# A change to a kernel

A Trainium2 kernel in raw Bass. Each change is traced through the code before it is run; then its result is given, and at the end why.

## The inputs

From the reference program:

~~~python
kernel_name = 'mk_vit_tower_cls_d1_tok_img768_r4_37ea9d'
~~~

The reference program's inputs, by name, type and shape:

~~~text
x: float32 [8, 3, 128, 128]
cls_tok: float32 [1, 1, 192]
L0_tok_patch_w: float32 [192, 3, 16, 16]
L0_tok_patch_b: float32 [192]
L0_tok_ln_g: float32 [192]
L0_tok_ln_b: float32 [192]
L0_tok_qkv_w: float32 [192, 576]
L0_tok_qkv_b: float32 [576]
L0_tok_proj_w: float32 [192, 192]
L0_tok_proj_b: float32 [192]
L0_tok_ff1_w: float32 [192, 768]
L0_tok_ff1_b: float32 [768]
L0_tok_ff2_w: float32 [768, 192]
L0_tok_ff2_b: float32 [192]
L0_attn_qkv_w: float32 [576, 192]
L0_attn_proj_w: float32 [192, 192]
L0_attn_proj_b: float32 [192]
L0_attn_rand_matrix: float32 [12, 16, 32]
L0_ffn_norm1_w: float32 [192]
L0_ffn_norm1_b: float32 [192]
L0_ffn_qkv_w: float32 [576, 192]
L0_ffn_qkv_b: float32 [576]
L0_ffn_proj_w: float32 [192, 192]
L0_ffn_proj_b: float32 [192]
L0_ffn_norm2_w: float32 [192]
L0_ffn_norm2_b: float32 [192]
L0_ffn_w_gate: float32 [192, 8]
L0_ffn_W1: float32 [8, 192, 768]
L0_ffn_b1: float32 [8, 768]
L0_ffn_W2: float32 [8, 768, 192]
L0_ffn_b2: float32 [8, 192]
~~~

## The kernel

This version passes the check below. Parts that the changes do not touch are left out, as marked.

~~~python
from contextlib import ExitStack
import numpy as np
import concourse.bass as bass
from concourse import mybir
F32 = mybir.dt.float32
F32R = mybir.dt.float32r
ALU = mybir.AluOpType
ACT = mybir.ActivationFunctionType
AXX = mybir.AxisListType.X
IMAGES = 8
PATCHES = 64
TOKENS = PATCHES + 1
D = 192
CH = 96
KC = D // CH
HEADS = 12
HD = D // HEADS
PAD = 32
HPC = 128 // PAD
HC = HEADS // HPC
HQ = HEADS // KC
HIDDEN = 768
FC = HIDDEN // 128
EXPERTS = 8
GROUPS = 2
GI = IMAGES // GROUPS
ALL = IMAGES * TOKENS
# ... lines 28 to 30 left out
EPS = 1e-5
DENOM_EPS = 1e-12
FEATURES = 2 * HD
SCALE = float(HD) ** -0.5
COLS96 = ["patch_b", "tok_ln_g", "tok_ln_b", "tok_ff2_b", "tok_proj_b", "perf_proj_b",
          "n1_w", "n1_b", "ffn_proj_b", "n2_w", "n2_b", "cls", "tok_q_b", "tok_k_b", "ffn_q_b", "ffn_k_b"]
COLS128 = [("tok_ff1_b", FC), ("tok_v_b", HC), ("ffn_v_b", HC), ("b1", EXPERTS * FC),
           ("feat_add", 1), ("feat_mul", 1)]
def build_tower(nc, dram, out):
    ctx = ExitStack()
    with ctx:
        def sem(name):
            return ctx.enter_context(nc.semaphore(name))
# ... lines 44 to 54 left out
        earlier = own("earlier", [128, EXPERTS, EXPERTS])
        pos = own("pos", [CH, KC, PATCHES])
# ... lines 57 to 59 left out
        cols128 = own("cols128", [128, sum(w for _, w in COLS128)])
        w_gate = own("w_gate", [CH, KC, EXPERTS])
        b2 = own("b2", [EXPERTS, D])
        proj_b_eff = own("proj_b_eff", [CH, 2, KC])
        eps_col = own("eps_col", [CH, 1])
        eps_eps_col = own("eps_eps_col", [CH, 1])
        def vec(name, c=None):
            i = 2 * COLS96.index(name)
            return cols96[:, i:i + KC] if c is None else cols96[:, i + c:i + c + 1]
        def place128(name):
            return sum(w for _, w in COLS128[:[n for n, _ in COLS128].index(name)])
        def col(name, j):
            i = place128(name) + j
            return cols128[:, i:i + 1]
# ... lines 74 to 95 left out
        ff1_w = tok_place("ff1_w", [CH, KC, HIDDEN])
        ff2_w = tok_place("ff2_w", [128, FC, D])
        wq = {"tok": tok_place("tok_wq", [CH, KC, D])}
        wk = {"tok": tok_place("tok_wk", [CH, KC, D])}
        wv = {"tok": tok_place("tok_wv", [CH, KC, D])}
        wo = {"tok": tok_place("tok_wo", [128, HC, D])}
        for blk in ("perf", "ffn"):
            width = HC * 128 if blk == "perf" else D
            wq[blk] = own(f"{blk}_wq", [CH, KC, width])
            wk[blk] = own(f"{blk}_wk", [CH, KC, width])
            wv[blk] = own(f"{blk}_wv", [CH, KC, D])
            wo[blk] = own(f"{blk}_wo", [128, HC, D])
# ... lines 108 to 115 left out
        oT = place("oT", [128, HC, ALL], at_u + 4 * 3 * FC * ALL + 4 * HC * ALL)
        prob = place("prob", [TOKENS, HEADS, TOKENS], at_u)
        eprob = place("eprob", [TOKENS, HEADS, TOKENS], at_u + 3136)
        probT = place("probT", [TOKENS, HEADS, TOKENS], at_u + 6272)
# ... lines 120 to 127 left out
        vpad = own("vpad", [TOKENS, HEADS, PAD])
        rowmax = own("rowmax", [TOKENS, 2, HEADS])
        den = own("den", [128, HC, TOKENS])
        rden = own("rden", [128, HC, TOKENS])
        lden = own("lden", [128, HC, TOKENS])
        o_img = own("o_img", [128, HC, TOKENS])
# ... lines 134 to 151 left out
        cmp_gt = own("cmp_gt", [GATE_ROWS, GATE_TILES, EXPERTS, EXPERTS])
        cmp_eq = own("cmp_eq", [GATE_ROWS, GATE_TILES, EXPERTS, EXPERTS])
        rank = own("rank", [GATE_ROWS, GATE_TILES * EXPERTS])
        gsum = own("gsum", [GATE_ROWS, GATE_TILES])
        gates = own("gates", [GATE_ROWS, GATE_TILES, EXPERTS])
        ps = ctx.enter_context(nc.psum_tensor("ps", [128, 8, 512], F32))
# ... lines 158 to 170 stand in the diff
        tokx_ready = sem("tokx_ready")
        posb_ready = sem("posb_ready")
        id0_ready = sem("id0_ready")
        consts_set = sem("consts_set")
        ln_mean = sem("ln_mean")
        ln_xc = sem("ln_xc")
# ... lines 177 to 209 left out
        pbe_ready = sem("pbe_ready")
        pbe_done = sem("pbe_done")
# ... lines 212 to 218 left out
        kl_ready = sem("kl_ready")
        kf_done = sem("kf_done")
        kv_ready = sem("kv_ready")
        kv_taken = sem("kv_taken")
        clamp_done = sem("clamp_done")
        perf_vready = sem("perf_vready")
# ... lines 225 to 231 stand in the diff
        xl_ready = sem("xl_ready")
        gl_ready = sem("gl_ready")
        gchain = sem("gchain")
        gexp = sem("gexp")
        gt_ready = sem("gt_ready")
        gt_taken = sem("gt_taken")
# ... lines 238 to 257 left out
        block = ctx.enter_context(nc.Block())
        def cols(g, tokens):
            return slice(g * GI * tokens, (g + 1) * GI * tokens)
        def mean_bank(n, g):
            return 4 * (n % 2) + 2 * g
        def var_bank(n, g):
# ... lines 264 to 270 stand in the diff
            for i in range(PS):
                k = slice(2 * i, 2 * i + 2)
                sp.dma_start(patch_w[:, k], dram["patch_w"][:, k]).then_inc(loaded[f"patch_w{i}"], 16)
# ... lines 274 to 280 stand in the diff
                sp.wait_ge(w1_lo, u)
                sp.dma_start(w1f[:], row(dram["w1"])).then_inc(w1_loaded, 16)
            def second_weights(u, row):
                sp.wait_ge(w2_lo, u)
                sp.dma_start(w2f[:], row(dram["w2"])).then_inc(w2_loaded, 16)
            def next_gates(u, s):
                sp.dma_start(gate_b[s][:], gates_dram[bass.ds(u, 1), :].partition_broadcast(128)
# ... lines 288 to 294 left out
            with sp.Fori(0, (EXPERTS - 2) // 2) as i:
                for s in range(2):
                    u = 2 * i + (2 + s)
                    first_weights(u, lambda w: w[bass.ds(u, 1)].rearrange("o p k n -> (o p) k n"))
                    second_weights(u, lambda w: w[bass.ds(u, 1)].rearrange("o p k n -> (o p) k n"))
# ... lines 300 to 306 left out
        def _(pool):
            def copies(T, q_dst, q_src, x_src, q_read, x_read, before, rest):
                def one(b):
                    n = before + b
                    if not (isinstance(n, int) and n == 0):
                        pool.wait_ge(q_read, n)
                    nc.gpsimd.tensor_copy(q_dst[:, :, 0:T], q_src[:, :, bass.ds(b * T, T)]).then_inc(q_copied, 1)
                    if not (isinstance(n, int) and n == 0):
                        pool.wait_ge(x_read, n)
                    nc.gpsimd.tensor_copy(x_img[:, :, 0:T], x_src[:, :, bass.ds(b * T, T)]).then_inc(x_copied, 1)
# ... lines 317 to 320 left out
            def lo1(s, u):
                pool.wait_ge(w1_hi, u + 1)
                nc.gpsimd.tensor_tensor(w1l[s][:], w1f[:], w1h[s][:].bitcast(F32), ALU.subtract).then_inc(w1_lo, 1)
            def lo2(s, u):
                pool.wait_ge(w2_hi, u + 1)
                nc.gpsimd.tensor_tensor(w2l[s][:], w2f[:], w2h[s][:].bitcast(F32), ALU.subtract).then_inc(w2_lo, 1)
# ... lines 327 to 332 left out
            for g in range(GROUPS):
                c = cols(g, TOKENS)
                pool.wait_ge(ln_rstd, 2 * GROUPS + g + 1)
                nc.gpsimd.tensor_tensor(x2[:, :, c], xc[:, :, c],
                                        rstd[:, c].unsqueeze(1).to_broadcast([CH, KC, NG]),
                                        ALU.mult).then_inc(x2_ready, 1)
# ... lines 339 to 341 left out
            for g in range(GROUPS):
                c = cols(g, TOKENS)
                pool.wait_ge(xh_ready, g + 1)
                nc.gpsimd.tensor_tensor(xl[:, :, c], nrm[:, :, c], xh[:, :, c].bitcast(F32),
                                        ALU.subtract).then_inc(xl_ready, 1)
# ... lines 347 to 356 left out
        def _(act):
# ... lines 358 to 363 left out
            def twice_scale(n, T, g):
                c = cols(g, T)
                act.wait_ge(ln_var, GROUPS * n + g + 1)
                nc.scalar.activation(rstd2[:, c], ps[0:CH, var_bank(n, g), 0:GI * T], ACT.Ln,
                                     scale=1.0 + EPS, bias=eps_eps_col[:, 0:1]).then_inc(twice_log, 1)
                act.wait_ge(twice_log, g + 1)
                nc.scalar.activation(rstd2[:, c], rstd2[:, c], ACT.Exp, scale=-0.5).then_inc(twice_rstd, 1)
            def scale(n, T, g):
                c, v = cols(g, T), GROUPS * n + g + 1
                act.wait_ge(ln_var, v)
                nc.scalar.activation(rstd[:, c], ps[0:CH, var_bank(n, g), 0:GI * T], ACT.Ln,
                                     bias=eps_col[:, 0:1]).then_inc(ln_log, 1)
                act.wait_ge(ln_log, v)
                nc.scalar.activation(rstd[:, c], rstd[:, c], ACT.Exp, scale=-0.5).then_inc(ln_rstd, 1)
            def gelus(f):
                for g in range(GROUPS):
                    for m in range(FC):
                        t = (f * GROUPS + g) * FC + m
                        act.wait_ge(ff1_ready, t + 1)
                        nc.scalar.activation(hid[:, m, cols(g, PATCHES)], ps[:, FF1_0 + t % 4, 0:GI * PATCHES],
                                             ACT.Gelu_apprx_tanh, bias=col("tok_ff1_b", m)).then_inc(ff1_gelu, 1)
            def take_q(a, T, bias, tiles):
                for i in tiles:
# ... lines 387 to 389 left out
                    nc.scalar.activation(qS[:, c, cols(g, T)], ps[0:CH, Q0 + t % 2, 0:GI * T], ACT.Identity,
                                         bias=vec(bias, c)).then_inc(q_taken, 1)
            def attention(a, T):
                def exp(b):
                    n = IMAGES * a + b
                    act.wait_ge(sub_done, n + 1)
                    act.wait_ge(pt_ready, n)
                    nc.scalar.activation(eprob[0:T, :, 0:T], prob[0:T, :, 0:T], ACT.Exp,
                                         scale=SCALE).then_inc(exp_done, 1)
                def take_v(b):
                    n = IMAGES * a + b
                    act.wait_ge(v_ready, n + 1)
                    nc.scalar.copy(vpad[0:T, :, 0:HD],
                                   ps[0:T, VB, 0:D].rearrange("p (h d) -> p h d", d=HD)).then_inc(v_taken, 1)
                def take_pt(b):
                    n = IMAGES * a + b
                    act.wait_ge(pt_ready, n + 1)
                    half = HEADS // 2
                    for j in range(2):
                        last = nc.scalar.copy(
                            probT[0:T, half * j:half * (j + 1), 0:T],
                            ps[0:T, PT0 + j, 0:half * T].rearrange("p (h t) -> p h t", t=T))
                    last.then_inc(pt_taken, 1)
                def reciprocal(b):
                    n = IMAGES * a + b
                    act.wait_ge(den_ready, n + 1)
                    nc.scalar.activation(lden[:, :, 0:T], den[:, :, 0:T], ACT.Ln).then_inc(den_log, 1)
                    act.wait_ge(den_log, n + 1)
                    nc.scalar.activation(rden[:, :, 0:T], lden[:, :, 0:T], ACT.Exp,
                                         scale=-1.0).then_inc(rden_ready, 1)
                exp(0)
                take_v(0)
                take_pt(0)
                with act.Fori(1, IMAGES) as b:
                    exp(b)
                    reciprocal(b - 1)
                    take_v(b)
                    take_pt(b)
                reciprocal(IMAGES - 1)
# ... lines 429 to 432 left out
            for g in range(GROUPS):
                for m in range(KC):
                    act.wait_ge(patch_ready, 2 * g + m + 1)
                    last = nc.scalar.activation(tokx[:, m, cols(g, PATCHES)],
                                                ps[0:CH, PATCH0 + 2 * g + m, 0:GI * PATCHES],
                                                ACT.Identity, bias=vec("patch_b", m))
                last.then_inc(tokx_ready, 1)
            act.wait_ge(consts_set, 2)
            for g in range(GROUPS):
                squares(0, PATCHES, g)
                scale(0, PATCHES, g)
            act.wait_ge(loaded["cols128"], 16)
# ... lines 445 to 447 left out
            attention(0, PATCHES)
# ... lines 449 to 452 left out
            def feature_input(t):
# ... lines 454 to 456 left out
                nc.scalar.activation(flin[:, t % 2, :], ps[:, t % 4, 0:NG], ACT.Identity,
                                     scale=col("feat_mul", 0), bias=col("feat_add", 0)).then_inc(f_lin, 1)
            squares(1, TOKENS, 0)
            scale(1, TOKENS, 0)
# ... lines 461 to 463 left out
            scale(1, TOKENS, 1)
            for t in range(2, 2 * GROUPS * HC):
                feature_input(t)
            for g in range(GROUPS):
                for c in range(HC):
                    t = HC * g + c
                    act.wait_ge(qf_ready, t + 1)
                    nc.scalar.activation(qT[:, c, cols(g, TOKENS)], ps[:, 4 + t % 2, 0:NG],
                                         ACT.Exp).then_inc(qf_done, 1)
            def take_kv(b):
                act.wait_ge(kv_ready, b + 1)
                for j in range(HPC):
                    r = slice(PAD * j, PAD * (j + 1))
                    last = nc.scalar.activation(
                        kvbd[r, :, r], ps[r, KVB, 0:HC * 128].rearrange("p (c n) -> p c n", c=HC)[:, :, r],
                        ACT.Copy, scale=1.0 / FEATURES)
                last.then_inc(kv_taken, 1)
            def key_features(b, half):
                act.wait_ge(kl_ready, b + 1)
                nc.scalar.activation(kfeat[:, half], ps[0:TOKENS, KLB[half], 0:HC * 128],
                                     ACT.Exp).then_inc(kf_done, 1)
            def take_values(b):
                act.wait_ge(perf_vready, b + 1)
                if not (isinstance(b, int) and b == 0):
                    act.wait_ge(kv_ready, b)
                nc.scalar.copy(vpad[:, :, 0:HD],
                               ps[0:TOKENS, PVB, 0:D].rearrange("p (h d) -> p h d", d=HD)
                               ).then_inc(perf_vtaken, 1)
            def take_out(n):
                act.wait_ge(perf_oready, n)
                if not (isinstance(n, int) and n == 1):
# ... lines 495 to 506 stand in the diff
            perf_step(1, 0)
            perf_step(2, 1)
            with act.Fori(3, IMAGES - 1, 2) as b:
                perf_step(b, 0)
# ... lines 511 to 517 stand in the diff
            squares(2, TOKENS, 1)
            take_q(1, TOKENS, "ffn_q_b", [0])
            twice_scale(2, TOKENS, 1)
            scale(2, TOKENS, 1)
            take_q(1, TOKENS, "ffn_q_b", range(1, GROUPS * KC))
            attention(1, TOKENS)
            for g in range(GROUPS):
                squares(3, TOKENS, g)
                scale(3, TOKENS, g)
            act.wait_ge(gchain, 8)
            nc.scalar.activation(gates[:], logit[:], ACT.Exp).then_inc(gexp, 1)
# ... lines 529 to 538 left out
            def gelu(u, m):
# ... lines 540 to 542 left out
                nc.scalar.activation(hg[:, m, :].rearrange("p (g t) -> p g t", g=GROUPS), ps[:, p:p + 2, 0:NG],
                                     ACT.Gelu, bias=cols128[:, bass.ds(place128("b1") + t, 1)]).then_inc(e1_gelu, 1)
# ... lines 545 to 563 left out
        def _(dve):
            def centre_tokens(n, T, src, g):
# ... lines 566 to 568 left out
                nc.vector.tensor_tensor(xc[:, :, c], src[:, :, c], mean, ALU.subtract).then_inc(ln_xc, 1)
            def scale_tokens(n, T, g, dst=z, by=rstd, ready=ln_rstd, turn=None):
# ... lines 571 to 573 left out
                nc.vector.tensor_tensor(dst[:, :, c], xc[:, :, c], by[:, c].unsqueeze(1).to_broadcast(
                    [CH, KC, GI * T]), ALU.mult).then_inc(ln_z, 1)
            def affine(n, g, w, b, dst, done):
                dve.wait_ge(ln_z, GROUPS * n + g + 1)
                for c in range(KC):
                    last = nc.vector.tensor_scalar(dst[:, c, cols(g, TOKENS)], z[:, c, cols(g, TOKENS)],
                                                   vec(w, c), vec(b, c), ALU.mult, ALU.add)
                last.then_inc(done, 1)
            def take_k(a, T, bias, tiles):
                for i in tiles:
                    g, c = divmod(i, KC)
                    t = a * GROUPS * KC + i
                    dve.wait_ge(k_ready, t + 1)
                    nc.vector.scalar_tensor_tensor(
                        kbd[:, c, :, cols(g, T)],
                        ps[0:CH, K0 + t % 2, 0:GI * T].unsqueeze(1).to_broadcast([CH, HQ, GI * T]),
                        vec(bias, c),
# ... lines 591 to 597 stand in the diff
                    sc = ps[0:T, 2 * half:2 * half + KC, 0:HQ * T].rearrange("p c (h t) -> p c h t", t=T)
                    nc.vector.tensor_reduce(rowmax[0:T, half].rearrange("p (c h) -> p c h", c=KC), sc,
                                            AXX, ALU.max).then_inc(max_ready, 1)
                    dve.wait_ge(max_ready, n + 1)
                    if not (isinstance(n, int) and n == 0):
                        dve.wait_ge(exp_done, n)
                    m = rowmax[0:T, half].rearrange("p (c h) -> p c h", c=KC).unsqueeze(3).to_broadcast(
                        [T, KC, HQ, T])
                    nc.vector.tensor_tensor(
                        prob[0:T, :, 0:T].rearrange("p (c h) t -> p c h t", c=KC), sc, m,
                        ALU.subtract).then_inc(sub_done, 1)
                def normalise(n1):
                    dve.wait_ge(consts_set, 4)
                    dve.wait_ge(o_ready, n1)
                    o = ps[:, OB, 0:HC * T].rearrange("p (c t) -> p c t", t=T)
                    nc.vector.stream_shuffle(den[:, :, 0:T], o, shuffle).then_inc(den_ready, 1)
                    dve.wait_ge(rden_ready, n1)
# ... lines 615 to 621 stand in the diff
                    normalise(n)
                    centre(n + 2, 1)
                    normalise(n + 1)
                normalise(first + IMAGES - 1)
                between()
                normalise(first + IMAGES)
            def take_proj(p, T, g, m, fn):
                dve.wait_ge(proj_ready, 4 * p + 2 * g + m + 1)
# ... lines 630 to 638 stand in the diff
            nc.vector.memset(ones_row[:], 1.0).then_inc(consts_set, 1)
            nc.vector.memset(kvbd[:], 0.0).then_inc(consts_set, 1)
            dve.wait_ge(loaded["pos"], 16)
            dve.wait_ge(loaded["cols96"], 16)
            for c in range(KC):
                last = nc.vector.tensor_scalar(pos_b[:, c, :], pos[:, c, :], vec("tok_ln_b", c), None, ALU.add)
            last.then_inc(posb_ready, 1)
            def positioned(g):
                c = cols(g, PATCHES)
                dve.wait_ge(ln_z, g + 1)
                for k in range(KC):
                    last = nc.vector.scalar_tensor_tensor(
                        id0[:, k, c].rearrange("p (b t) -> p b t", t=PATCHES),
                        z[:, k, c].rearrange("p (b t) -> p b t", t=PATCHES), vec("tok_ln_g", k),
                        pos_b[:, k, :].unsqueeze(1).to_broadcast([CH, GI, PATCHES]), ALU.mult, ALU.add)
                last.then_inc(id0_ready, 1)
            centre_tokens(0, PATCHES, tokx, 0)
            scale_tokens(0, PATCHES, 0)
            dve.wait_ge(posb_ready, 1)
            positioned(0)
# ... lines 659 to 664 stand in the diff
            for g in range(GROUPS):
                for m in range(KC):
                    take_ff2(0, g, m, lambda g, m, c, p: nc.vector.tensor_scalar(
                        ffo[:, m, c], p, vec("tok_ff2_b", m), None, ALU.add))
            dve.wait_ge(loaded["headmask"], 16)
            take_k(0, PATCHES, "tok_k_b", range(GROUPS * KC))
            def take_tok_proj(g, m):
                take_proj(0, PATCHES, g, m, lambda m, c, p: nc.vector.scalar_tensor_tensor(
                    x1[:, m, c], p, proj_b_eff[:, 0, m:m + 1], id0[:, m, c], ALU.add, ALU.add))
# ... lines 674 to 680 stand in the diff
            nc.vector.tensor_copy(h_img[:, :, :, 0],
                                  vec("cls").unsqueeze(2).to_broadcast([CH, KC, IMAGES])).then_inc(cls_set, 1)
            def take_tokens(g, m):
                take_ff2(1, g, m, lambda g, m, c, p: nc.vector.scalar_tensor_tensor(
                    h_img[:, m, GI * g:GI * (g + 1), 1:TOKENS], p.rearrange("p (b t) -> p b t", t=PATCHES),
                    vec("tok_ff2_b", m), x1[:, m, c].rearrange("p (b t) -> p b t", t=PATCHES),
                    ALU.add, ALU.add))
            def feature(t):
# ... lines 689 to 691 left out
                nc.vector.tensor_tensor(dst[:, c % HC, cols(g, TOKENS)], flin[:, t % 2, :],
                                        ps[:, t % 4, 0:NG], ALU.mult).then_inc(f_done, 1)
            first_half(take_tokens)
# ... lines 695 to 702 left out
            scale_tokens(1, TOKENS, 1, nrm)
            for t in range(2, 2 * GROUPS * HC):
                feature(t)
            def normalise(n):
                dve.wait_ge(consts_set, 4)
                dve.wait_ge(perf_otaken, n)
# ... lines 709 to 719 stand in the diff
            with dve.Fori(1, IMAGES) as n:
                normalise(n)
            first_half(take_perf_proj)
            normalise(IMAGES)
            def scale_twice(g):
                scale_tokens(2, TOKENS, g, z, rstd2, twice_rstd, g + 1)
# ... lines 726 to 730 left out
            centre_tokens(2, TOKENS, h, 1)
            take_k(1, TOKENS, "ffn_k_b", [0])
            scale_twice(1)
            take_k(1, TOKENS, "ffn_k_b", range(1, GROUPS * KC))
            def take_ffn_proj(g, m):
                if g == m == 0:
# ... lines 737 to 743 stand in the diff
            for g in range(GROUPS):
                scale_tokens(3, TOKENS, g)
                affine(3, g, "n2_w", "n2_b", nrm, aff)
                affine(3, g, "n2_w", "n2_b", xh, xh_ready)
                if g == 0:
                    centre_tokens(3, TOKENS, xp, 1)
# ... lines 750 to 757 left out
            dve.wait_ge(loaded["earlier"], 16)
# ... lines 759 to 763 left out
            step(nc.vector.tensor_tensor(cmp_eq[:], cmp_eq[:],
                                         earlier[0:GATE_ROWS].unsqueeze(1).to_broadcast([GATE_ROWS, TT, EE, EE]),
                                         ALU.mult))
# ... lines 767 to 769 left out
            step(nc.vector.tensor_tensor(logit[:], logit[:],
                                         gsum[:].unsqueeze(2).to_broadcast([GATE_ROWS, TT, EE]), ALU.subtract))
            step(nc.vector.tensor_scalar(rank[:], rank[:], 2.0, None, ALU.is_lt))
            dve.wait_ge(gexp, 1)
            step(nc.vector.tensor_tensor(gates[:], gates[:], rank[:].rearrange("p (t e) -> p t e", e=EE), ALU.mult))
            step(nc.vector.tensor_reduce(gsum[:], gates[:], AXX, ALU.add))
            step(nc.vector.reciprocal(gsum[:], gsum[:]))
            step(nc.vector.tensor_tensor(gates[:], gates[:],
                                         gsum[:].unsqueeze(2).to_broadcast([GATE_ROWS, TT, EE]), ALU.mult))
# ... lines 779 to 785 left out
            def gate(t, m, s):
                dve.wait_ge(e1_gelu, t + 1)
                nc.vector.tensor_tensor(gh[m % 2][:], hg[:, m, :], gate_b[s][:], ALU.mult).then_inc(gated, 1)
            def iteration(u, s, turn, last=False):
                for m in range(FC):
                    t = FC * u + m
                    if not (isinstance(t, int) and t == 0):
# ... lines 793 to 799 left out
                    nc.vector.tensor_tensor(hl[:, m, :], gh[m % 2][:], hh[:, m, :].bitcast(F32),
                                            ALU.subtract).then_inc(h_lo, 1)
# ... lines 802 to 816 left out
        def _(pe):
            def product(dst, pairs):
                for i, (lhsT, rhs) in enumerate(pairs):
                    last = nc.tensor.matmul(dst, lhsT, rhs, start=i == 0, stop=i == len(pairs) - 1)
                return last
            def means(n, T, src, g):
                product(ps[0:CH, mean_bank(n, g), 0:GI * T],
                        [(mean_w[:], src[:, k, cols(g, T)]) for k in range(KC)]).then_inc(ln_mean, 1)
            def variances(n, T, g):
                pe.wait_ge(ln_sq, GROUPS * n + g + 1)
                product(ps[0:CH, var_bank(n, g), 0:GI * T],
# ... lines 828 to 843 left out
                means(n, T, src, 1)
                if filler:
                    filler()
                variances(n, T, 1)
            def feed_forward(f, src, wait_src):
                for g in range(GROUPS):
# ... lines 850 to 855 stand in the diff
                                [(ff1_w[:, k, m * 128:(m + 1) * 128], src[:, k, cols(g, PATCHES)])
                                 for k in range(KC)]).then_inc(ff1_ready, 1)
            def ff2_tile(f, g, m):
                pe.wait_ge(ff1_gelu, (f * GROUPS + g + 1) * FC)
                product(ps[0:CH, 2 * g + m, 0:GI * PATCHES],
                        [(ff2_w[:, k, m * CH:(m + 1) * CH], hid[:, k, cols(g, PATCHES)])
                         for k in range(FC)]).then_inc(ff2_ready, 1)
            def queries_keys(a, blk, T, src, tiles):
                for i in tiles:
                    g, c = divmod(i, KC)
                    t = a * GROUPS * KC + i
                    if i >= 2:
                        pe.wait_ge(q_taken, t - 1)
                        pe.wait_ge(k_taken, t - 1)
                    for w, bank, done in ((wq, Q0 + t % 2, q_ready), (wk, K0 + t % 2, k_ready)):
# ... lines 871 to 882 stand in the diff
                    if not (isinstance(n, int) and n < first + 2):
                        pe.wait_ge(sub_done, n - 1)
                    for c in range(KC):
                        last = nc.tensor.matmul(
                            ps[0:T, 2 * half + c, 0:HQ * T].rearrange("p (h t) -> p h t", t=T),
                            q_img[0:CH, c, 0:T], kbd[:, c, :, bass.ds((n - first) * T, T)],
                            start=True, stop=True)
                    last.then_inc(s_ready, 1)
                def vals(n):
                    pe.wait_ge(x_copied, n + IMAGES * (k - a) + 1)
                    if not (isinstance(n, int) and n == 0):
                        pe.wait_ge(v_taken, n)
                    product(ps[0:T, VB, 0:D],
                            [(x_img[:, c, 0:T], wv[blk][:, c, :]) for c in range(KC)]).then_inc(v_ready, 1)
                def transposes(n):
                    have("ident")
                    pe.wait_ge(exp_done, n + 1)
                    if not (isinstance(n, int) and n == 0):
                        pe.wait_ge(pt_taken, n)
                    for i in range(HEADS):
                        j, o = divmod(i, HEADS // 2)
                        last = nc.tensor.transpose(ps[0:T, PT0 + j, o * T:(o + 1) * T], eprob[0:T, i, 0:T],
                                                   ident[0:T, 0:T])
                    last.then_inc(pt_ready, 1)
                def output_free(n1):
                    if not (isinstance(n1, int) and n1 == 1):
                        pe.wait_ge(o_done, n1 - 1)
                def weigh(n1):
                    pe.wait_ge(consts_set, 1)
                    pe.wait_ge(pt_taken, n1)
                    pe.wait_ge(v_taken, n1)
                    for i in range(HEADS):
                        c, j = divmod(i, HPC)
                        last = nc.tensor.matmul(ps[PAD * j:PAD * (j + 1), OB, c * T:(c + 1) * T],
                                                vpad[0:T, i, :], probT[0:T, i, 0:T], start=True, stop=True)
# ... lines 918 to 920 left out
                        scores(n + 1, half)
                    output_free(n)
                    vals(n)
                    weigh(n)
                    transposes(n)
# ... lines 926 to 936 stand in the diff
                    step(n + 1, 0)
                step(first + IMAGES - 2, 1)
                step(first + IMAGES - 1, 0, last=True)
                pe.wait_ge(o_done, first + GI)
                project(k, blk, T, 0, 0)
                project(k, blk, T, 0, 1)
                output_free(first + IMAGES)
                weigh(first + IMAGES)
            def project(p, blk, T, g, m):
                product(ps[0:CH, proj_bank(p, g, m), 0:GI * T],
                        [(wo[blk][:, c, m * CH:(m + 1) * CH], oT[:, c, cols(g, T)])
                         for c in range(HC)]).then_inc(proj_ready, 1)
            def have(*names):
                for name in names:
                    pe.wait_ge(loaded[name], 16)
            def patch_sums(g, m, ks):
                for k in ks:
                    last = nc.tensor.matmul(ps[0:CH, PATCH0 + 2 * g + m, 0:GI * PATCHES],
                                            patch_w[:, k, m * CH:(m + 1) * CH],
                                            patches[:, k, cols(g, PATCHES)], start=k == 0, stop=k == FC - 1)
                return last
            def last_patch_sums(g, m):
                patch_sums(g, m, range(FC - 2, FC)).then_inc(patch_ready, 1)
            for i in range(PS):
                have(f"patch_w{i}", f"patches{i}")
                if i < PS - 1:
                    for g in range(GROUPS):
                        for m in range(KC):
                            patch_sums(g, m, range(2 * i, 2 * i + 2))
            last_patch_sums(0, 0)
# ... lines 967 to 972 stand in the diff
                for m in range(KC):
                    ff2_tile(0, g, m)
            have("tok_wq", "tok_wk", "tok_wv", "tok_wo", "ident", "cols128")
# ... lines 976 to 982 stand in the diff
            feed_forward(1, x1, lambda g: pe.wait_ge(proj_taken, 2 * (g + 1)))
            ff2_tile(1, 0, 0)
            ff2_tile(1, 0, 1)
            have("perf_wq", "perf_wk", "rand_w", "perf_wv", "perf_wo")
            def feature_product(t):
# ... lines 988 to 992 left out
                product(ps[:, t % 4, 0:NG], [(w[:, k, o:o + 128], nrm[:, k, cols(g, TOKENS)])
# ... lines 994 to 1005 left out
            for g in range(GROUPS):
                pe.wait_ge(f_done, 2 * HC * g + HC)
                for c in range(HC):
# ... lines 1009 to 1011 left out
                    product(ps[:, 4 + t % 2, 0:NG],
                            [(rand_w[:, c, :], fq[:, c, cols(g, TOKENS)])]).then_inc(qf_ready, 1)
            def key_logits(b, half):
                pe.wait_ge(q_copied, IMAGES + b + 1)
                if not (isinstance(b, int) and b < 2):
# ... lines 1017 to 1021 left out
            def perf_values(b):
                pe.wait_ge(x_copied, IMAGES + b + 1)
                if not (isinstance(b, int) and b == 0):
                    pe.wait_ge(perf_vtaken, b)
                product(ps[0:TOKENS, PVB, 0:D],
                        [(x_img[:, c], wv["perf"][:, c, :]) for c in range(KC)]).then_inc(perf_vready, 1)
            def keys_values(b, half):
                pe.wait_ge(kf_done, b + 1)
                pe.wait_ge(perf_vtaken, b + 1)
                for c in range(HC):
                    last = nc.tensor.matmul(ps[:, KVB, c * 128:(c + 1) * 128],
                                            kfeat[:, half, c * 128:(c + 1) * 128],
                                            vpad[:, c * HPC:(c + 1) * HPC, :], start=True, stop=True)
                last.then_inc(kv_ready, 1)
            def perf_out(n):
                pe.wait_ge(kv_taken, n)
                if not (isinstance(n, int) and n == 1):
                    pe.wait_ge(perf_otaken, n - 1)
                for c in range(HC):
                    last = nc.tensor.matmul(ps[:, POB, c * TOKENS:(c + 1) * TOKENS], kvbd[:, c, :],
                                            qT[:, c, bass.ds((n - 1) * TOKENS, TOKENS)],
# ... lines 1043 to 1047 left out
            def perf_step(b, half, last=False):
# ... lines 1049 to 1051 left out
                if not (isinstance(b, int) and b == 0):
# ... lines 1053 to 1062 left out
            pe.wait_ge(perf_odone, GI)
# ... lines 1064 to 1066 left out
            have("ffn_wq", "ffn_wk", "ffn_wv", "ffn_wo", "w_gate", "b2")
            def first_queries_keys():
                pe.wait_ge(aff, 1)
                queries_keys(1, "ffn", TOKENS, nrm, [0])
            def last_perf_proj(g, m):
                pe.wait_ge(perf_odone, IMAGES)
                project(1, "perf", TOKENS, g, m)
            then_layernorm(2, TOKENS, h, last_perf_proj, proj_taken, (6, 8), early=True,
                           filler=first_queries_keys)
# ... lines 1076 to 1082 stand in the diff
                                   [(nrm[:, k, t * GATE_ROWS:(t + 1) * GATE_ROWS], w_gate[:, k, :])
                                    for k in range(KC)])
                return last
            def first_logits():
                pe.wait_ge(aff, GROUPS + 1)
                logits(range(NG // GATE_ROWS))
            def last_ffn_proj(g, m):
                pe.wait_ge(o_done, 2 * IMAGES)
                project(2, "ffn", TOKENS, g, m)
# ... lines 1092 to 1107 left out
            def second_biases():
                pe.wait_ge(g0_taken, GROUPS)
                for g in range(GROUPS):
                    for m in range(KC):
                        nc.tensor.matmul(ps[0:CH, 4 + 2 * g + m, 0:NG], b2[:, m * CH:(m + 1) * CH],
                                         gates_T[:, cols(g, TOKENS)], start=True, stop=False)
            def first_layer(u, s, m):
                t = FC * u + m
                if not (isinstance(t, int) and t < 2):
# ... lines 1117 to 1119 left out
                for g in range(GROUPS):
                    c = cols(g, TOKENS)
                    last = product(ps[:, p + g, 0:NG],
# ... lines 1123 to 1140 left out
            def iteration(u, s):
                pe.wait_ge(w1_lo, u + 1)
                for m in range(FC):
                    first_layer(u, s, m)
                    if m == 0:
                        if not isinstance(u, int):
                            second_layer(u - 2, s, FC - 1)
                        continue
                    if m == 1:
                        pe.wait_ge(w2_lo, u)
                        if isinstance(u, int):
# ... lines 1152 to 1177 left out
def layout(a):
    def rows(w, part):
        return w.reshape(-1, part, w.shape[-1]).transpose(1, 0, 2)
    def twice(w):
        w = w.reshape(D, HEADS, HD)
        return rows(np.concatenate([w, w], axis=2).reshape(D, HEADS * PAD), CH)
    def pad_rows(w):
        out = np.zeros((HEADS, PAD, D), np.float32)
        out[:, :HD] = w.reshape(HEADS, HD, D)
        return rows(out.reshape(HEADS * PAD, D), 128)
    def pad_vec(v):
        out = np.zeros((HEADS, PAD), np.float32)
        out[:, :HD] = v.reshape(HEADS, HD)
# ... lines 1191 to 1195 left out
    o["ff1_w"] = rows(a["L0_tok_ff1_w"], CH)
    o["ff2_w"] = rows(a["L0_tok_ff2_w"], 128)
    for blk, w, p in (("tok", a["L0_tok_qkv_w"], a["L0_tok_proj_w"]),
                      ("perf", a["L0_attn_qkv_w"].T, a["L0_attn_proj_w"].T),
                      ("ffn", a["L0_ffn_qkv_w"].T, a["L0_ffn_proj_w"].T)):
        cut = twice if blk == "perf" else (lambda m: rows(m, CH))
        o[f"{blk}_wq"] = cut(w[:, 0:D])
        o[f"{blk}_wk"] = cut(w[:, D:2 * D])
        o[f"{blk}_wv"] = rows(w[:, 2 * D:3 * D], CH)
        o[f"{blk}_wo"] = pad_rows(p)
    r = np.zeros((HC, HPC, PAD, HPC, FEATURES), np.float32)
    for i in range(HEADS):
        c, j = divmod(i, HPC)
# ... lines 1209 to 1211 left out
    o["w_gate"] = rows(a["L0_ffn_w_gate"], CH)
    o["b2"] = a["L0_ffn_b2"]
    o["w1"] = a["L0_ffn_W1"].reshape(EXPERTS, KC, CH, HIDDEN).transpose(0, 2, 1, 3)
    o["w2"] = a["L0_ffn_W2"].reshape(EXPERTS, FC, 128, D).transpose(0, 2, 1, 3)
    v96 = {"patch_b": a["L0_tok_patch_b"], "tok_ln_g": a["L0_tok_ln_g"], "tok_ln_b": a["L0_tok_ln_b"],
           "tok_ff2_b": a["L0_tok_ff2_b"], "tok_proj_b": a["L0_tok_proj_b"],
           "perf_proj_b": a["L0_attn_proj_b"], "n1_w": a["L0_ffn_norm1_w"], "n1_b": a["L0_ffn_norm1_b"],
           "ffn_proj_b": a["L0_ffn_proj_b"], "n2_w": a["L0_ffn_norm2_w"], "n2_b": a["L0_ffn_norm2_b"],
           "cls": a["cls_tok"]}
    for blk, bias in (("tok", a["L0_tok_qkv_b"]), ("ffn", a["L0_ffn_qkv_b"])):
        v96[f"{blk}_q_b"], v96[f"{blk}_k_b"] = bias[0:D], bias[D:2 * D]
    o["cols96"] = np.concatenate([v96[n].reshape(KC, CH).T for n in COLS96], axis=1)
    upper = (np.arange(128) % PAD >= HD)[:, None]
# ... lines 1225 to 1228 left out
    for blk, bias in (("tok", a["L0_tok_qkv_b"]), ("ffn", a["L0_ffn_qkv_b"])):
        v128[f"{blk}_v_b"] = pad_vec(bias[2 * D:])
    o["cols128"] = np.concatenate([v128[n] for n, _ in COLS128], axis=1)
# ... lines 1232 to 1235 left out
    o["earlier"] = np.broadcast_to((e[None, :] < e[:, None]).astype(np.float32), (128, EXPERTS, EXPERTS))
    o["pos"] = rows(positions().T, CH)
# ... lines 1238 to 1251 left out
~~~

## The check

Each version is built for the chip and then run in the instruction-level simulator with its race detector on. The run must end, and the outputs must be finite and agree with the reference within bounds. A version can fail by a data race, a semaphore race, a deadlock, NaN or inf, wrong values, a read of memory that it has not written, or a refusal by the build. The simulator fills memory that was never written with NaN and refuses most reads of bytes that still belong to an earlier tile.

## Change 1, to the kernel above

~~~diff
--- before.py
+++ after.py
@@ -158,13 +158,14 @@
         gates_dram = nc.dram_tensor("gates_by_expert", [EXPERTS, ALL], F32, kind="Internal").ap()
         PS = FC // 2
         loads = [("cols96", cols96), ("mean_w", mean_w),
-                 ("pos", pos), ("ff1_w", ff1_w), ("cols128", cols128), ("ff2_w", ff2_w),
+                 ("pos", pos), ("ff1_w", ff1_w), ("cols128", cols128), ("tok_wo", wo["tok"]),
+                 ("ffn_wo", wo["ffn"]), ("ff2_w", ff2_w),
                  ("tok_wq", wq["tok"]), ("tok_wk", wk["tok"]), ("headmask", headmask), ("ident", ident),
-                 ("tok_wv", wv["tok"]), ("tok_wo", wo["tok"]),
+                 ("tok_wv", wv["tok"]),
                  ("perf_wq", wq["perf"]), ("perf_wk", wk["perf"]), ("rand_w", rand_w),
                  ("perf_wv", wv["perf"]), ("perf_wo", wo["perf"]),
                  ("ffn_wq", wq["ffn"]), ("ffn_wk", wk["ffn"]), ("ffn_wv", wv["ffn"]),
-                 ("ffn_wo", wo["ffn"]), ("w_gate", w_gate), ("earlier", earlier), ("b2", b2)]
+                 ("w_gate", w_gate), ("earlier", earlier), ("b2", b2)]
         loaded = {name: sem(f"loaded_{name}") for name, _ in loads}
         loaded |= {f"{name}{i}": sem(f"loaded_{name}{i}") for name in ("patch_w", "patches") for i in range(PS)}
         patch_ready = sem("patch_ready")
@@ -225,7 +226,10 @@
         perf_vtaken = sem("perf_vtaken")
         perf_oready = sem("perf_oready")
         perf_den = sem("perf_den")
+        perf_log = sem("perf_log")
         perf_rden = sem("perf_rden")
+        perf_prod = sem("perf_prod")
+        perf_better = sem("perf_better")
         perf_otaken = sem("perf_otaken")
         perf_odone = sem("perf_odone")
         xh_ready = sem("xh_ready")
@@ -264,7 +268,7 @@
             return 4 * (n % 2) + 2 * g + 1
         def proj_bank(p, g, m):
             return 4 * (p % 2) + 2 * g + m
-        PATCH0, FF1_0, Q0, K0, PT0, VB, OB = 4, 4, 4, 6, 4, 6, 7
+        PATCH0, FF1_0, BIAS, Q0, K0, PT0, VB, OB = 4, 4, 7, 4, 6, 4, 6, 7
         KLB, PVB, KVB, POB = (0, 7), 1, 2, 3
         @block.sync
         def _(sp):
@@ -274,7 +278,7 @@
                 sp.dma_start(patches[:, k], dram["patches"][:, k]).then_inc(loaded[f"patches{i}"], 16)
             for name, dst in loads:
                 sp.dma_start(dst[:], dram[name]).then_inc(loaded[name], 16)
-                if name == "tok_wo":
+                if name == "tok_wv":
                     sp.dma_start(w1f[:], dram["w1"][0]).then_inc(w1_loaded, 16)
                     sp.dma_start(w2f[:], dram["w2"][0]).then_inc(w2_loaded, 16)
             def first_weights(u, row):
@@ -495,12 +499,19 @@
                     act.wait_ge(perf_odone, n - 1)
                 nc.scalar.copy(o_img[:], ps[:, POB, 0:HC * TOKENS].rearrange("p (c t) -> p c t", t=TOKENS)
                                ).then_inc(perf_otaken, 1)
+            def sums_reciprocal(n):
+                act.wait_ge(clamp_done, n)
+                nc.scalar.activation(rden[:], lden[:], ACT.Ln).then_inc(perf_log, 1)
+                act.wait_ge(perf_log, n)
+                nc.scalar.activation(rden[:], rden[:], ACT.Exp, scale=-1.0).then_inc(perf_rden, 1)
             def perf_step(b, half):
                 key_features(b + 1, half)
                 if not (isinstance(b, int) and b == 0):
                     take_out(b)
                 take_values(b + 1)
                 take_kv(b)
+                if not (isinstance(b, int) and b == 0):
+                    sums_reciprocal(b)
             key_features(0, 0)
             take_values(0)
             perf_step(0, 1)
@@ -511,7 +522,9 @@
                 perf_step(b + 1, 1)
             take_out(IMAGES - 1)
             take_kv(IMAGES - 1)
+            sums_reciprocal(IMAGES - 1)
             take_out(IMAGES)
+            sums_reciprocal(IMAGES)
             squares(2, TOKENS, 0)
             twice_scale(2, TOKENS, 0)
             scale(2, TOKENS, 0)
@@ -591,7 +604,7 @@
                         headmask[:].unsqueeze(2).to_broadcast([CH, HQ, GI * T]),
                         ALU.add, ALU.mult).then_inc(k_taken, 1)
             shuffle = [HD + i % HD for i in range(PAD)]
-            def attention(a, T, bias, between):
+            def attention(a, T, between):
                 first = IMAGES * a
                 def centre(n, half):
                     dve.wait_ge(s_ready, n + 1)
@@ -615,7 +628,6 @@
                     nc.vector.tensor_tensor(oT[:, :, bass.ds((n1 - first - 1) * T, T)], o, rden[:, :, 0:T],
                                             ALU.mult).then_inc(o_done, 1)
                 centre(first, 0)
-                bias()
                 centre(first + 1, 1)
                 with dve.Fori(first + 1, first + IMAGES - 1, 2) as n:
                     centre(n + 1, 0)
@@ -630,9 +642,8 @@
                 fn(m, cols(g, T), ps[0:CH, proj_bank(p, g, m), 0:GI * T]).then_inc(proj_taken, 1)
             def proj_bias(i, name):
                 dve.wait_ge(pbe_ready, i + 1)
-                nc.vector.tensor_tensor(proj_b_eff[:, i, :], ps[0:CH, OB, 0:KC], vec(name),
+                nc.vector.tensor_tensor(proj_b_eff[:, i, :], ps[0:CH, BIAS, KC * i:KC * (i + 1)], vec(name),
                                         ALU.add).then_inc(pbe_done, 1)
-                dve.wait_ge(pbe_done, i + 1)
             nc.vector.memset(vpad[:], 1.0).then_inc(consts_set, 1)
             nc.vector.memset(eps_eps_col[:], EPS * EPS)
             nc.vector.memset(eps_col[:], EPS).then_inc(consts_set, 1)
@@ -659,6 +670,8 @@
             centre_tokens(0, PATCHES, tokx, 1)
             scale_tokens(0, PATCHES, 1)
             positioned(1)
+            proj_bias(0, "tok_proj_b")
+            proj_bias(1, "ffn_proj_b")
             def take_ff2(f, g, m, fn):
                 dve.wait_ge(ff2_ready, 4 * f + 2 * g + m + 1)
                 fn(g, m, cols(g, PATCHES), ps[0:CH, 2 * g + m, 0:GI * PATCHES]).then_inc(ff2_taken, 1)
@@ -674,7 +687,8 @@
             def first_half(take):
                 take(0, 0)
                 take(0, 1)
-            attention(0, PATCHES, lambda: proj_bias(0, "tok_proj_b"), lambda: first_half(take_tok_proj))
+            dve.wait_ge(pbe_done, 2)
+            attention(0, PATCHES, lambda: first_half(take_tok_proj))
             take_tok_proj(1, 0)
             take_tok_proj(1, 1)
             h_img = h[:].rearrange("p k (b t) -> p k b t", t=TOKENS)
@@ -709,11 +723,14 @@
                 nc.vector.stream_shuffle(den[:], o_img[:], shuffle).then_inc(perf_den, 1)
                 dve.wait_ge(perf_den, n)
                 nc.vector.tensor_scalar(lden[:], den[:], DENOM_EPS, None, ALU.max).then_inc(clamp_done, 1)
-                dve.wait_ge(clamp_done, n)
-                nc.vector.reciprocal(rden[:], lden[:]).then_inc(perf_rden, 1)
                 dve.wait_ge(perf_rden, n)
-                nc.vector.tensor_tensor(oT[:, :, bass.ds((n - 1) * TOKENS, TOKENS)], o_img[:], rden[:],
-                                        ALU.mult).then_inc(perf_odone, 1)
+                nc.vector.tensor_tensor(den[:], lden[:], rden[:], ALU.mult).then_inc(perf_prod, 1)
+                dve.wait_ge(perf_prod, n)
+                nc.vector.scalar_tensor_tensor(den[:], den[:], 2.0, rden[:], ALU.subtract, ALU.mult
+                                               ).then_inc(perf_better, 1)
+                dve.wait_ge(perf_better, n)
+                nc.vector.scalar_tensor_tensor(oT[:, :, bass.ds((n - 1) * TOKENS, TOKENS)], den[:], -1.0,
+                                               o_img[:], ALU.mult, ALU.mult).then_inc(perf_odone, 1)
             def take_perf_proj(g, m):
                 take_proj(1, TOKENS, g, m, lambda m, c, p: nc.vector.scalar_tensor_tensor(
                     h[:, m, c], p, vec("perf_proj_b", m), h[:, m, c], ALU.add, ALU.add))
@@ -737,7 +754,7 @@
                     dve.wait_ge(x2_ready, GROUPS)
                 take_proj(2, TOKENS, g, m, lambda m, c, p: nc.vector.scalar_tensor_tensor(
                     xp[:, m, c], p, proj_b_eff[:, 1, m:m + 1], x2[:, m, c], ALU.add, ALU.add))
-            attention(1, TOKENS, lambda: proj_bias(1, "ffn_proj_b"), lambda: first_half(take_ffn_proj))
+            attention(1, TOKENS, lambda: first_half(take_ffn_proj))
             centre_tokens(3, TOKENS, xp, 0)
             take_ffn_proj(1, 0)
             take_ffn_proj(1, 1)
@@ -850,6 +867,8 @@
                     wait_src(g)
                     for m in range(FC):
                         t = (f * GROUPS + g) * FC + m
+                        if t == BIAS - FF1_0:
+                            pe.wait_ge(pbe_done, 2)
                         if t % (GROUPS * FC) >= 4:
                             pe.wait_ge(ff1_gelu, t - 3)
                         product(ps[:, FF1_0 + t % 4, 0:GI * PATCHES],
@@ -871,12 +890,12 @@
                         product(ps[0:CH, bank, 0:GI * T],
                                 [(w[blk][:, k, c * CH:(c + 1) * CH], src[:, k, cols(g, T)])
                                  for k in range(KC)]).then_inc(done, 1)
-            def value_bias(blk, name):
+            def value_bias(i, blk, name):
                 for m in range(KC):
-                    last = product(ps[0:CH, OB, m:m + 1],
+                    last = product(ps[0:CH, BIAS, KC * i + m:KC * i + m + 1],
                                    [(wo[blk][:, c, m * CH:(m + 1) * CH], col(name, c)) for c in range(HC)])
                 last.then_inc(pbe_ready, 1)
-            def attention(a, k, T, blk, bias_name):
+            def attention(a, k, T, blk):
                 first = IMAGES * a
                 def scores(n, half):
                     pe.wait_ge(q_copied, n + IMAGES * (k - a) + 1)
@@ -926,11 +945,9 @@
                 pe.wait_ge(k_taken, KC * (GROUPS * a + 1))
                 scores(first, 0)
                 pe.wait_ge(k_taken, KC * GROUPS * (a + 1))
-                value_bias(blk, bias_name)
                 scores(first + 1, 1)
                 vals(first)
                 transposes(first)
-                pe.wait_ge(pbe_done, a + 1)
                 step(first + 1, 0)
                 with pe.Fori(first + 2, first + IMAGES - 2, 2) as n:
                     step(n, 1)
@@ -967,6 +984,9 @@
             last_patch_sums(0, 1)
             have("mean_w")
             then_layernorm(0, PATCHES, tokx, last_patch_sums, tokx_ready, (1, 2))
+            have("cols128", "tok_wo", "ffn_wo")
+            value_bias(0, "tok", "tok_v_b")
+            value_bias(1, "ffn", "ffn_v_b")
             have("ff1_w", "ff2_w")
             feed_forward(0, id0, lambda g: pe.wait_ge(id0_ready, g + 1))
             for g in range(GROUPS):
@@ -976,7 +996,7 @@
             for g in range(GROUPS):
                 pe.wait_ge(ff2_taken, 2 * (g + 1))
                 queries_keys(0, "tok", PATCHES, ffo, range(KC * g, KC * (g + 1)))
-            attention(0, 0, PATCHES, "tok", "tok_v_b")
+            attention(0, 0, PATCHES, "tok")
             pe.wait_ge(o_done, IMAGES)
             project(0, "tok", PATCHES, 1, 0)
             project(0, "tok", PATCHES, 1, 1)
@@ -1076,7 +1096,7 @@
             queries_keys(1, "ffn", TOKENS, nrm, range(1, KC))
             pe.wait_ge(aff, GROUPS)
             queries_keys(1, "ffn", TOKENS, nrm, range(KC, GROUPS * KC))
-            attention(1, 2, TOKENS, "ffn", "ffn_v_b")
+            attention(1, 2, TOKENS, "ffn")
             def logits(tiles):
                 for t in tiles:
                     last = product(ps[0:GATE_ROWS, 4, t * EXPERTS:(t + 1) * EXPERTS],
~~~

### Trace

1. The diff, hunk by hunk.
- `loads`: `tok_wo` and `ffn_wo` move ahead of `ff2_w`.
- Semaphores `perf_log`, `perf_prod` and `perf_better` are new.
- `BIAS` = 7 is a new PSUM bank name.
- The first w1f/w2f load now follows `tok_wv`.
- ACT: `sums_reciprocal(n)` is added in `perf_step` and twice at the tail. It reads `lden` and writes `rden`.
- DVE attention loses its `bias()` call. `proj_bias` reads bank 7 columns 2i..2i+1, loses its closing wait, and is called twice after `positioned(1)`. A wait `pbe_done >= 2` precedes attention 0.
- DVE perf `normalise`: the reciprocal is replaced by a product and two `scalar_tensor_tensor` instructions.
- PE: `feed_forward` waits `pbe_done >= 2` at t == 3. `value_bias(i, ...)` writes bank 7 columns 2i and 2i+1, moved ahead of the first feed-forward. Attention loses both the bias and its wait.

2. Loads. Does anything still wait on a name that is gone, or read before arrival? Each name stays in the list once. The w1f trigger `if name == "tok_wv"` matches one entry, so w1 and w2 are each loaded once there. PE does `have("cols128", "tok_wo", "ffn_wo")` before `value_bias`, covering both weights and the bias columns. `ffn_wo` is an `own` buffer, so an earlier load disturbs no other name. `tok_wo` keeps its place and had no wait before its DMA in the old order either. The body of `tok_place` is left out. Nothing printed shows a new overlap.

3. Bank 7 before `value_bias`. The patch sums for g=1, m=1 use PATCH0+3 = 7, and ACT reads it into `tokx`. Can PE overwrite it early? `last.then_inc(tokx_ready, 1)` sits on the m=1 read of each group. `then_layernorm(0, ..., tokx_ready, (1, 2))` has to see 2 before the g=1 means read `tokx`; the wait line itself is left out, but the turns are printed. The layernorm's own banks are 0, 1, 2 and 3. `value_bias` follows, so that read is finished.

4. Bank 7 after it. Feed-forward tile t uses bank 4 + t%4, so t = 0, 1, 2 use 4, 5, 6 and t = 3 uses 7. `if t == BIAS - FF1_0: pe.wait_ge(pbe_done, 2)` fires at t = 3 with f = 0, before any overwrite. Tile t = 7 waits for gelu count 4. With f = 1, t starts at 12, so the wait is not repeated, and it is not needed. Later K0 and OB uses of bank 7 follow in PE order. The removed `pbe_done` wait in attention therefore has nothing left to protect.

5. Does the t = 3 wait make a cycle? DVE reaches `proj_bias` after `positioned(1)`, which needs the g=1 variances. PE issued those before `value_bias`. ACT runs both `scale(0, ...)` calls before any gelu. Inside `feed_forward`, PE tiles 0..2 wait only for `id0_ready >= 1`. No link leads back to t = 3.

6. The two biases share one bank. `proj_bias(0)` waits `pbe_ready >= 1` and reads bank 7, columns 0:2, partitions 0..95. `value_bias(1)` writes columns 2:4 of the same bank and quadrants, and PE issues it with no wait after the first. Is there an order? PE makes none, and DVE waits for 1 rather than 2, so none is stated. The bytes are disjoint. The start flag of the second group clears written-bits, not data, and the first group is already complete, so the values stay right. The Trainium skill's PSUM page says that different engines in the same bank and quadrant collide even at disjoint columns if they coincide in time.

7. Can they coincide? `value_bias(0)` and `(1)` stand behind one joint `have`, so the second is a handful of one-column matmuls right behind the first. DVE must first see variances(1), then the Ln and Exp on ACT, then `scale_tokens(0, PATCHES, 1)` and `positioned(1)`. That is several wide instructions, normally well over the length of twelve tiny matmuls. An overlap needs the `ffn_wo` DMA to land late enough that DVE is already waiting. Queued ahead of it after the patches are about 0.6 MB of `ff1_w`, about 0.3 MB of `tok_wo` and small tensors, and `ffn_wo` itself adds about 0.3 MB. That is a few microseconds beside a layernorm chain over two groups that is longer. The overlap is not met on the likely schedule, but the ordering gap remains as a bank-level risk.

8. `proj_b_eff`. Both calls add `vec(name)`, with `cols96` waited earlier by DVE. Index 0 is tok and index 1 is ffn, matching `proj_b_eff[:, 0, ...]` and `[:, 1, ...]`. `dve.wait_ge(pbe_done, 2)` stands before attention 0 and so before both uses.

9. `sums_reciprocal` counts. `perf_step(0, 1)` skips it. Steps 1 and 2 give n = 1, 2. The loop `Fori(3, 7, 2)` gives 3, 4 then 5, 6. The tail gives 7 and 8. Each n occurs once, in order, so `perf_log >= n` and `perf_rden >= n` match. It is the only writer of those increments; the DVE reciprocal that raised `perf_rden` is removed.

10. Deadlock in the perf loop, trip n = 4. ACT `take_out(4)` waits `perf_odone >= 3`, which needs `sums_reciprocal(3)`, issued in the step before. DVE then shuffles and clamps, raising `clamp_done` to 4. ACT meanwhile does `take_values(5)` and `take_kv(4)`, whose printed waits depend on PE, and then `sums_reciprocal(4)`. At the tail, DVE does trips 1..7, then `first_half(take_perf_proj)`, which needs PE after `perf_odone >= 4`. PE's perf_out(8) needs `kv_taken` 8 and `perf_otaken` 7, both before ACT's waits of the tail. `normalise(8)` then supplies clamp 8. ACT's `squares(2, ..., 0)` comes after that. It closes.

11. Buffers. `rden` for n is written after clamp n. DVE had waited `perf_better` n-1, the last reader of `rden`. `lden` for n is written after `perf_prod` n-1, and ACT's read of it ended before `perf_rden` n-1. `den` is reshuffled after `perf_otaken` n, and `take_out(n)` waits `perf_odone` n-1, so the final read of `den` and `o_img` is done. The ACT pair is ordered by `perf_log`. Each DVE read-after-write has its own wait, as the Trainium skill's VectorE page requires.

12. Arithmetic. With l = `lden` and r near 1/l: den = l·r, then (l·r − 2)·r, then times −1 times `o_img`, which is o·r·(2 − l·r). That is a Newton step with the right sign. l is at least 1e-12, so Ln is finite and 1/l is in fp32 range. All operands are SBUF tiles of [128, HC, TOKENS], and the output slice of `oT` is unchanged.

13. Weighing. The new perf chain closes in count, order and value. The riskiest new access is the DVE read of bank 7 in `proj_bias(0)` against the PE write of `value_bias(1)`. No semaphore closes it; only disjoint columns and the long layernorm path before the read keep them apart. If the check counts any unordered use of one bank, a data race is the first failure. The overwrite that would harm values is closed by `pe.wait_ge(pbe_done, 2)`. The forecast leans to a pass, with that bank as the main doubt.

Verdict before the run: it passes the check (chance of passing: 60 in 100).

### Result

The version failed with a data race.

~~~text
PsumBankConflict: PSUM bank conflict (core 0): DVE READ(ps) and the earlier PE WRITE(ps) both use PSUM bank 7, partitions 0-31, and nothing orders them: the earlier instruction is PE instruction #44 and engine DVE is only synchronized with PE instructions through #38.
Prior Instruction I-1587 :  PE Matmult out=[dt.float32@ps_set+3587:[[4096, 96], [1, 1]]] in=[dt.float32@cols128_56_set+11:[[62, 128], [1, 1]], dt.float32@ffn_wo_84_set+480:[[576, 128], [1, 96]]] start_tensor_calc=False stop_tensor_calc=True tile_size=(128, 128) tile_position=(0, 0)  update:S[pbe_ready]++1
Current Instruction I-998 : DVE TensorTensor wait:S[pbe_ready]>=1 out=[dt.float32@proj_b_eff_59_set:[[4, 96], [1, 2]]] in=[dt.float32@ps_set+3584:[[4096, 96], [1, 2]], dt.float32@cols96_55_set+8:[[32, 96], [1, 2]]] op=AluOpType.add  update:S[pbe_done]++1
~~~

## Trying a fix

Step 6 found it. The DVE read at `ps` offset 3584 waits `pbe_ready` >= 1, which covers PE through #38; #44, six matmuls on, ends `value_bias(1)` at 3587, in bank 7. The moved `value_bias` pair needs `proj_bias` to wait for both increments.

~~~diff
--- before.py
+++ after.py
@@ -642,5 +642,5 @@
                 fn(m, cols(g, T), ps[0:CH, proj_bank(p, g, m), 0:GI * T]).then_inc(proj_taken, 1)
             def proj_bias(i, name):
-                dve.wait_ge(pbe_ready, i + 1)
+                dve.wait_ge(pbe_ready, 2)
                 nc.vector.tensor_tensor(proj_b_eff[:, i, :], ps[0:CH, BIAS, KC * i:KC * (i + 1)], vec(name),
                                         ALU.add).then_inc(pbe_done, 1)
~~~

Both `proj_bias` reads now follow the last matmul of both `value_bias` groups, and the next PE write to bank 7 still waits for `pbe_done` 2. PE issues both groups behind DMA waits alone, so the larger count makes no cycle. Exactly two increments exist, so 2 is reachable. What remains is a fault that this one hid, such as in the new reciprocal chain, whose counts and buffer turns appear to close. Chance of passing: 88 in 100.

The patched version passed the check.

The run confirms that waiting for both increments removes the reported conflict and that no other fault shows in the check; the patched version was not run on a chip. The patch cures the fault and keeps the whole change. It gives up the overlap of the first bias read with the second group's matmuls, which one shared bank forbids. The forecast's "behind DMA waits alone" is false: PE also passes `pe.wait_ge(ln_sq, ...)` first, whose producers do not wait for the biases.

## Why change 1 failed

The deciding rule goes by bank and quadrant, not by bytes; the Trainium skill's PSUM page states it. Before the change, `pe.wait_ge(pbe_done, a + 1)` in each attention put the first bias read before the second bias's matmuls, so a count of 1 was enough.

On a chip the PSUM page says a coincident PE write and VectorE read raise `PSUM_COLLISION` and can return wrong data, disjoint columns included. Nothing forbids the overlap, though the layernorm chain before the read makes it rare; not run on a chip.

The trace in hindsight. Step 6 found the pair, quoted the page's rule and stated that no semaphore orders it. Step 7 then set it aside on estimated DMA and layernorm times: "The overlap is not met on the likely schedule". The message says "nothing orders them": the detector judges order, not likely timing, so those estimates could not decide the case. Step 13 named the deciding condition, an unordered use of one bank, and still forecast a pass.

Step 7 also argued from waits on `variances(1)`, which PE issues before `value_bias`; they cannot order DVE after the bias matmuls. In step 10, "both before ACT's waits of the tail" is false, though harmless: `perf_otaken` 7 comes from `take_out(IMAGES - 1)` and `kv_taken` 8 from `take_kv(IMAGES - 1)`, both inside the tail.

To carry over. When PE writes two groups into one PSUM bank and the same quadrants and another engine reads the first group's columns, check that the read waits for the second group's last matmul, or that PE waits for the read before it starts the second group; disjoint columns and a long chain before the read do not order them.
